# A change to a kernel

A Trainium2 kernel in raw Bass. Each change is traced through the code before it is run; then its result is given, and at the end why.

## The inputs

From the reference program:

~~~python
kernel_name = 'mk_gnn_preln_d1_gnn_r8_954763'
_drawn_inputs = setup_inputs
def setup_inputs(seed: int=0):
    np.random.seed(seed)
    _w = jnp.asarray
    def _rec_inputs():
        import jax
        import jax.numpy as jnp
        _gk = jax.random.key(seed)
        x = -0.000202 + 1 * jax.random.normal(jax.random.fold_in(_gk, 1), (12500, 128), jnp.float32)
        src = jax.random.randint(jax.random.fold_in(_gk, 2), (400000,), 0, 12500, jnp.int32)
        dst = jax.random.randint(jax.random.fold_in(_gk, 3), (400000,), 0, 12500, jnp.int32)
        _o = jnp.argsort(dst, stable=True)
        src = src[_o]
        dst = dst[_o]
        return (x, src, dst)
    x, src, dst = _rec_inputs()
    def _L0_gnn_setup():
        import jax, jax.numpy as jnp
        import numpy as np
        N_NODES = 6250
        N_EDGES = 100000
        DIM = 128
        BN_EPS = 1e-05
        key = jax.random.key(seed)
        ks = jax.random.split(key, 12)
        d = DIM
        s = 1.0 / np.sqrt(d)
        x = jax.random.normal(ks[0], (N_NODES, d), dtype=jnp.float32)
        edge_index = jax.random.randint(ks[1], (2, N_EDGES), 0, N_NODES, dtype=jnp.int64)
        W_msg = jax.random.uniform(ks[2], (d, d), jnp.float32, -s, s)
        b_msg = jax.random.uniform(ks[3], (d,), jnp.float32, -s, s)
        sa = 1.0 / np.sqrt(2 * d)
        W_att = jax.random.uniform(ks[4], (2 * d, 1), jnp.float32, -sa, sa)
        b_att = jax.random.uniform(ks[5], (1,), jnp.float32, -sa, sa)
        W_ih = jax.random.uniform(ks[6], (3 * d, d), jnp.float32, -s, s)
        b_ih = jax.random.uniform(ks[7], (3 * d,), jnp.float32, -s, s)
        W_hh = jax.random.uniform(ks[8], (3 * d, d), jnp.float32, -s, s)
        b_hh = jax.random.uniform(ks[9], (3 * d,), jnp.float32, -s, s)
        gamma = jnp.ones((d,), jnp.float32)
        beta = jnp.zeros((d,), jnp.float32)
        return {'x': x, 'edge_index': edge_index, 'W_msg': W_msg, 'b_msg': b_msg, 'W_att': W_att, 'b_att': b_att, 'W_ih': W_ih, 'b_ih': b_ih, 'W_hh': W_hh, 'b_hh': b_hh, 'gamma': gamma, 'beta': beta}
    _L0_gnn_all = _L0_gnn_setup()
    _L0_gnn_in = {k: v for k, v in _L0_gnn_all.items() if k in ('W_msg', 'b_msg', 'W_att', 'b_att', 'W_ih', 'b_ih', 'W_hh', 'b_hh', 'gamma', 'beta')}
    del _L0_gnn_all
    return {'x': x, 'src': src, 'dst': dst, 'L0_gnn_W_msg': _L0_gnn_in['W_msg'], 'L0_gnn_b_msg': _L0_gnn_in['b_msg'], 'L0_gnn_W_att': _L0_gnn_in['W_att'], 'L0_gnn_b_att': _L0_gnn_in['b_att'], 'L0_gnn_W_ih': _L0_gnn_in['W_ih'], 'L0_gnn_b_ih': _L0_gnn_in['b_ih'], 'L0_gnn_W_hh': _L0_gnn_in['W_hh'], 'L0_gnn_b_hh': _L0_gnn_in['b_hh'], 'L0_gnn_gamma': _L0_gnn_in['gamma'], 'L0_gnn_beta': _L0_gnn_in['beta']}
def setup_inputs(seed=0):
    import zlib
    import numpy as np
    out = dict(_drawn_inputs(seed))
    spreads = {'L0_gnn_gamma': (1.0, 0.2), 'L0_gnn_beta': (0.0, 0.1)}
    factors = {'L0_gnn_b_ih': 4.688, 'L0_gnn_b_hh': 4.889}
    for name, (base, spread) in spreads.items():
        noise = np.random.default_rng([zlib.crc32(name.encode()), seed]).standard_normal(out[name].shape)
        drawn = base * np.exp(spread * noise) if base else spread * noise
        out[name] = jnp.asarray(drawn.astype(out[name].dtype))
    for name, factor in factors.items():
        out[name] = (out[name] * factor).astype(out[name].dtype)
    return out
~~~

## The kernel

This version passes the check below. Parts that the changes do not touch are left out, as marked.

~~~python
from contextlib import ExitStack
import concourse.bass as bass
from concourse import mybir
F32 = mybir.dt.float32
BF16 = mybir.dt.bfloat16
I32 = mybir.dt.int32
U32 = mybir.dt.uint32
ALU = mybir.AluOpType
ACT = mybir.ActivationFunctionType
AX_X = mybir.AxisListType.X
ENGINE = mybir.EngineType
P = 128
CHUNK = 512
TPC = CHUNK // P
EPS = 1e-5
BLOCKS = 52
UNITS = BLOCKS + 1
STEPS_U = 40
SET = 40
GROUP = 10
GROUPS_S = SET // GROUP
SPARSE = 1480
SETS = SPARSE // SET
GROUPS = SPARSE // GROUP
LAST_TILES = 10
WIN = 64
PAIR = 2
PAIRS_B = P // PAIR
BATCH = 8
BEATS = PAIRS_B // BATCH
PER_BEAT = STEPS_U // BEATS
PARTS = 36
PARTS_AT = 3
DENSE_AT = 7
# ... lines 35 to 45 stand in the diff
ZEROED = 384
STEP = 128
BOUNDED = "node ids: 0 to the number of nodes by their definition, then held at the first dense node"
def first_tile(u):
    return (SPARSE - LAST_TILES) * u // BLOCKS if u <= BLOCKS else SPARSE
def tiles_before(u, s):
    n = first_tile(u + 1) - first_tile(u)
    return first_tile(u) + (min(s, n) if u == BLOCKS else s * n // STEPS_U)
def tile_at(u, s):
    t = tiles_before(u, s)
    return t if tiles_before(u, s + 1) > t else None
def tile_behind(u, s, lag):
    t = SPARSE - LAST_TILES + s if u == BLOCKS else tile_at(u, s)
    return t - lag if t is not None and lag <= t < SPARSE + lag else None
def groups_before(u, s):
    return GROUPS if u == BLOCKS and s > LAST_TILES + GROUP_LAG else max(0, tiles_before(u, s) - GROUP_LAG - 1) // GROUP
def groups_needed(j):
    return min(GROUPS, 16 * (j // 5) + (6, 9, 12, 15, 18)[j % 5])
def gru_jobs(steps):
    jobs, at, gathered = [], {}, 0
    for u in range(UNITS):
        for slot, s in enumerate(GRU_AT):
            if slot in ((4,) if u == BLOCKS else (1, 3)):
                continue
            ready = sum(1 for j in range(gathered, steps) if groups_needed(j) <= groups_before(u, s))
            if slot == 0 and u >= 2:
                job = ("dense", u - 2)
# ... lines 73 to 88 left out
def tiles_of(width):
    return [(j, min(P, width - j * P)) for j in range(-(-width // P))]
def wait_reuse(engine, semaphore, times):
    if not (isinstance(times, int) and times <= 0):
        engine.wait_ge(semaphore, times)
def gnn_program(nc, x, src, dst, W_msg, b_msg, W_att, b_att, W_ih, b_ih, W_hh, b_hh, gamma, beta, out):
    NODES, D = x.shape
    EDGES = src.shape[0]
    assert D == P and EDGES % P == 0
    TILES = EDGES // P
    ROW = D + 1
    WIDE = D + 2
    HI = -(-NODES // P)
    CHUNKS = -(-NODES // CHUNK)
    LAST = NODES - (CHUNKS - 1) * CHUNK
    D0 = NODES - BLOCKS * P
    GEDGES = GROUP * P
    GROWS = GROUPS // 2
# ... lines 107 to 120 left out
    assert TILES % 2 == 1 and SPARSE < TILES and FINE <= P and GROWS <= P and HI <= P and 5 * GROWS <= 512 and KEYS <= 256
    assert SPARSE % SET == 0 and GROUPS % 2 == 0 and DENSE_AT + PARTS < STEPS_U + 4 and PARTS_AT + PARTS < STEPS_U and SETS > 2 and TILES % 16 == 5
    assert B_FIRST < HI and first_tile(1) >= GATES_EARLY and ZEROED <= D0 and -(-STEPS // 5) <= WIN and all(
        groups_needed(j) <= GROUPS for j in range(STEPS))
# ... lines 125 to 128 left out
    idx_dram = nc.dram_tensor("sparse_src", (P, SPARSE), U32, kind="Internal").ap()
    rel_dram = nc.dram_tensor("sparse_dst", (P, SPARSE), F32, kind="Internal").ap()
# ... lines 131 to 133 left out
    slow_agg = nc.dram_tensor("slow_agg", (NODES, D), F32, kind="Internal").ap()
    b_row = b_dram.rearrange("(o n) -> o n", o=1)
    b_col = b_dram.rearrange("(n o) -> n o", o=1)
    def width_of(c):
        return LAST if c == CHUNKS - 1 else CHUNK
    with ExitStack() as ctx:
        def sb(name, shape, dt=F32):
            return ctx.enter_context(nc.sbuf_tensor(name, shape, dt))
        def sem(name):
            return ctx.enter_context(nc.semaphore(name))
# ... lines 144 to 146 left out
        A_W = HI * P
        A1_AT, A0_AT = AGG_W, AGG_W + A_W
        M_AT = A0_AT + A_W
# ... lines 150 to 153 left out
        LN_AT, KEY_AT = (A0_AT, A1_AT) if BLOCKS % 2 else (A1_AT, A0_AT)
        a_buf = [part(at, A_W).rearrange("p (h d) -> p h d", d=P) for at in (LN_AT, KEY_AT)]
        m_all = part(M_AT, HI * WIDE).rearrange("p (h d) -> p h d", d=WIDE)
        spot = [LN_AT]
        def place(width, rows=P):
            spot[0] += width
            return part(spot[0] - width, width, rows)
        xbuf = place(4 * CHUNK).rearrange("p (b t d) -> p b t d", b=4, d=P)
        src_rows = place(2 * GEDGES, GROWS)
        dst_rows = place(2 * GEDGES, GROWS)
        idx_cols = place(SPARSE)
# ... lines 165 to 178 left out
        zbuf = place(2 * CHUNK).rearrange("p (b t d) -> p b t d", b=2, d=P)
        rel_cols = place(SPARSE)
        assert spot[0] <= KEY_AT + A_W
        spot[0] = ZEROED
        lo_out = [place(QHALF * P // 2) for _ in range(2)]
        key_out = [place(QHALF * P) for _ in range(2)]
        b_turned = [place(P, rows) for rows in (B_FIRST, HI - B_FIRST)]
        stats = place(48).rearrange("p (b t s) -> p b t s", b=2, t=TPC)
        mv = place(16).rearrange("p (b t s) -> p b t s", b=2, t=TPC)
        std = place(8).rearrange("p (b t) -> p b t", b=2)
        rstd = place(8).rearrange("p (b t) -> p b t", b=2)
        q_at = place(QCOLS)
        q_row = place(QCOLS)
        q_tile = place(QCOLS)
        q_cnt = place(QCOLS)
        q_first = place(QCOLS)
        q_idx = place(QCOLS)
        q_tmp = place(QCOLS)
        assert spot[0] <= AGG_W
        X_AT = up(NODES, P)
        x_again = part(X_AT, HI * P).rearrange("p (t d) -> p t d", d=P)
        X_EARLY = (A0_AT - X_AT) // CHUNK
        X_DMAS = CHUNKS - 1 + len(tiles_of(LAST))
# ... lines 202 to 230 left out
        group_at = sb("group_at", [1, GROUPS], I32)
# ... lines 232 to 239 left out
        row_ring = sb("row_ring", [P, ROWS_RING, ROW])
        gate_ring = sb("gate_ring", [P, GATES_RING, WIN])
        lo_hot = sb("lo_hot", [P, 2, BATCH // 2, P, 2], BF16)
        key_hot = sb("key_hot", [P, 2, BATCH, HI, 2], BF16)
        h_blk = sb("h_blk", [P, 2, P])
        n_blk = sb("n_blk", [P, P])
        z_blk = sb("z_blk", [P, P])
        agg_blk = sb("agg_blk", [P, P])
# ... lines 248 to 253 stand in the diff
            return ps[:, 2 * (q % 2) + j // 2, (j % 2) * 256:(j % 2) * 256 + KEYS].rearrange("p (h w) -> p h w", w=2)
        def ps_quad(q):
            return ps[:, 2 * (q % 2):2 * (q % 2) + 2, :].rearrange("p b (t k) -> p (b t) k", t=2)[:, :, 0:KEYS].rearrange(
                "p t (h w) -> p h t w", w=2)
        def turn_bank(e):
            return 6 + e % 2 if e < 11 else e % 2 if e < TURNED else (AM_BANK, GRU_BANK)[e % 2]
        def gru_sums(w):
            return [ps[:, GRU_BANK, g * P:g * P + w] for g in range(4)]
# ... lines 262 to 265 left out
        waits_passed = sem("waits_passed")
        coarse_loaded = sem("coarse_loaded")
        coarse_cast = sem("coarse_cast")
        coarse_spread = sem("coarse_spread")
        starts_stored = sem("starts_stored")
        sparse_loaded = sem("sparse_loaded")
        bases_loaded = sem("bases_loaded")
        x_loaded = sems("x_loaded", 4)
        stats_done = sem("stats_done")
        mv_done = sem("mv_done")
        std_done = sem("std_done")
        rstd_done = sem("rstd_done")
        z_done = sem("z_done")
        z_turned = sem("z_turned")
        h_done = sem("h_done")
        rows_summed = sem("rows_summed")
        rows_done = sem("rows_done")
        table_stored = sem("table_stored")
        h_stored = sems("h_stored", 2)
        line = sem("dve_line")
        rows_found = sem("rows_found")
        tiles_found = sem("tiles_found")
        firsts_found = sem("firsts_found")
        near_gathered = sems("near_gathered", 2)
# ... lines 290 to 311 left out
        gates_ready = sem("gates_ready")
# ... lines 313 to 319 left out
        block_parts = sem("block_parts")
        block_kept = sem("block_kept")
# ... lines 322 to 405 left out
        def _(sp):
            def load_x(c):
                wait_reuse(sp, z_done, c - 3)
                if width_of(c) == CHUNK:
                    sp.dma_start(xbuf[:, c % 4, :, :], x[c * CHUNK:(c + 1) * CHUNK, :].rearrange("(t p) d -> p t d", p=P)
                                 ).then_inc(x_loaded[c % 4], 16)
                else:
                    for j, n in tiles_of(LAST):
                        sp.dma_start(xbuf[0:n, c % 4, j, :], x[c * CHUNK + j * P:c * CHUNK + j * P + n, :]
                                     ).then_inc(x_loaded[c % 4], 16)
            def store_h(c):
                sp.wait_ge(h_done, c + 1)
                sp.dma_start(hT_dram[:, c * CHUNK:c * CHUNK + width_of(c)], hbuf[:, c % 2, 0:width_of(c)]
                             ).then_inc(h_stored[c % 2], 16)
            def store_rows(c):
                sp.wait_ge(rows_done, c + 1)
                if width_of(c) == CHUNK:
                    sp.dma_start(table[c * CHUNK:(c + 1) * CHUNK, :].rearrange("(t p) d -> p t d", p=P),
                                 m_all[:, c * TPC:(c + 1) * TPC, 0:ROW]).then_inc(table_stored, 16)
                else:
                    for j, n in tiles_of(LAST):
                        sp.dma_start(table[c * CHUNK + j * P:c * CHUNK + j * P + n, :],
                                     m_all[0:n, c * TPC + j, 0:ROW]).then_inc(table_stored, 16)
# ... lines 429 to 466 left out
            sp.dma_start(w_table[:, 0:D], W_msg).then_inc(table_consts, 16)
            sp.dma_start(w_table[:, D:ROW], W_att[0:D, :]).then_inc(table_consts, 16)
            sp.dma_start(w_table[:, ROW:WIDE], W_att[D:2 * D, :]).then_inc(table_consts, 16)
            sp.dma_start(b_table[:, 0:D], b_msg.rearrange("(o d) -> o d", o=1).broadcast_to((P, D))).then_inc(table_consts, 16)
# ... lines 471 to 474 left out
            for c in range(CHUNKS + 3):
                if 4 <= c + 3 and c + 3 < CHUNKS and c:
                    load_x(c + 3)
                if 0 <= c - 2 < CHUNKS:
                    store_h(c - 2)
                if 0 <= c - 3 < CHUNKS:
# ... lines 481 to 501 left out
            for c in range(2):
                sp.wait_ge(h_stored[c], 16 * ((CHUNKS + 1 - c) // 2))
# ... lines 504 to 507 left out
            def x_rows(c):
                return x[c * CHUNK:(c + 1) * CHUNK, :].rearrange("(p t) d -> p t d", t=TPC)
            def load_x_again(c):
                if width_of(c) == CHUNK:
                    sp.dma_start(x_again[:, c * TPC:(c + 1) * TPC, :], x_rows(c)).then_inc(x_back, 16)
                else:
                    for j, n in tiles_of(LAST):
                        sp.dma_start(x_again[0:n, c * TPC + j, :], x[c * CHUNK + j * P:c * CHUNK + j * P + n, :]
                                     ).then_inc(x_back, 16)
            for u in range(UNITS):
                if u == BLOCKS:
                    sp.wait_ge(block_parts, PARTS * (BLOCKS - 1))
                    sp.dma_start(part(D0 + P, (BLOCKS - 3) * P), hn_dram[:, P:(BLOCKS - 2) * P]).then_inc(new_back, 16)
                    for c in range(X_EARLY):
                        load_x_again(c)
                if u and u + 1 < BLOCKS:
                    sp.wait_ge(pairs_built, u * (2 * BEATS))
                    load_keys(u + 1)
                if u + 2 < BLOCKS:
                    sp.wait_ge(gates_dense, u + 1)
                    load_score(u + 2)
                for s in range(STEPS_U):
                    t = tile_at(u, s)
                    if t is not None and t % SET == 0 and t and t // SET + 1 < SETS:
                        sp.wait_ge(tiles_summed, t)
                        load_set(t // SET + 1)
                    k = job_at(u, s, NEW_AT)
                    if k is not None:
                        after_new(k)
            sp.wait_ge(groups_added, GROUPS)
            sp.dma_start(part(D0, P), hn_dram[:, 0:P]).then_inc(new_back, 16)
            sp.wait_ge(block_parts, PARTS * BLOCKS)
            for c in range(X_EARLY, CHUNKS):
                load_x_again(c)
            with if_slow(sp, ENGINE.SP):
# ... lines 543 to 562 left out
                def slow_step(k, at, w, dense):
                    wait_reuse(sp, slow_new, k)
                    sp.sem_inc(waits_passed, 1)
                    if dense is not None:
# ... lines 567 to 570 left out
                    if dense is not None:
# ... lines 572 to 584 left out
            for c in range(CHUNKS):
                sp.wait_ge(o_done, c + 1)
                if width_of(c) == CHUNK:
                    sp.dma_start(out[c * CHUNK:(c + 1) * CHUNK, :].rearrange("(p t) d -> p t d", t=TPC),
                                 x_again[:, c * TPC:(c + 1) * TPC, :]).then_inc(o_stored, 16)
                else:
                    for j, n in tiles_of(LAST):
                        sp.dma_start(out[c * CHUNK + j * P:c * CHUNK + j * P + n, :], x_again[0:n, c * TPC + j, :]
                                     ).then_inc(o_stored, 16)
            sp.wait_ge(o_stored, 16 * (CHUNKS - 1 + len(tiles_of(LAST))))
        @block.gpsimd
        def _(pool):
            nc.gpsimd.memset(ones, 1.0).then_inc(ones_made, 1)
            nc.gpsimd.memset(eps[:, :], EPS).then_inc(consts_made, 1)
            nc.gpsimd.memset(b_table[:, D:ROW], 0.0).then_inc(consts_made, 1)
# ... lines 600 to 608 left out
            nc.gpsimd.memset(m_all[:, HI - 1, :], 0.0).then_inc(consts_made, 1)
# ... lines 610 to 638 left out
            pool.wait_ge(table_stored, 16 * (CHUNKS - 1 + len(tiles_of(LAST))))
            for t in range(SPARSE):
# ... lines 641 to 667 left out
        def _(act):
            def keep_edges(e):
                act.wait_ge(edges_turned, e + 1)
                bank = turn_bank(e)
                if e < 8:
                    c, j = e % 4 // 2, 5 * (e % 2)
                    cols = (idx_cols.bitcast(U32) if e < 4 else rel_cols)[:, c * GROWS * GROUP:(c + 1) * GROWS * GROUP]
                    nc.scalar.copy(cols.rearrange("e (p j) -> e j p", j=GROUP)[:, j:j + 5, :],
                                   ps[:, bank, 0:5 * GROWS].rearrange("e (j p) -> e j p", p=GROWS)).then_inc(edges_kept, 1)
                elif e < 10:
                    g = 3 * (e - 8)
                    nc.scalar.copy(gates[:, g:g + 3, :], ps[:, bank, 0:3 * P].rearrange("p (g d) -> p g d", d=P)
                                   ).then_inc(edges_kept, 1)
                elif e < 12:
                    rows = (B_FIRST, HI - B_FIRST)[e - 10]
                    nc.scalar.copy(b_turned[e - 10], ps[0:rows, bank, 0:P]).then_inc(edges_kept, 1)
                else:
# ... lines 685 to 687 left out
                    if (e - 12) % (2 * TURNS) < TURNS:
                        nc.scalar.copy(lo_out[half].bitcast(BF16)[:, cols], ps[:, bank, 0:n * P]).then_inc(edges_kept, 1)
                    else:
                        nc.scalar.copy(key_out[half].bitcast(BF16).rearrange("e (t w) -> e t w", w=2)[:, cols, :],
                                       ps[:, bank, 0:n * P].unsqueeze(2).broadcast_to((P, n * P, 2))).then_inc(edges_kept, 1)
# ... lines 693 to 705 left out
            for c in range(CHUNKS + 2):
                if 0 <= c - 2 < CHUNKS:
                    d, w = c - 2, width_of(c - 2)
                    act.wait_ge(z_turned, d + 1)
                    wait_reuse(act, h_stored[d % 2], 16 * (d // 2))
                    wait_reuse(act, rows_summed, d - 1)
                    nc.scalar.activation(hbuf[:, d % 2, 0:w], ps[:, d % 2, 0:w], ACT.Relu).then_inc(h_done, 1)
                if c < CHUNKS:
                    n = len(tiles_of(width_of(c)))
                    act.wait_ge(mv_done, c + 1)
                    wait_reuse(act, rstd_done, c - 1)
                    nc.scalar.activation(std[:, c % 2, 0:n], mv[:, c % 2, 0:n, 1], ACT.Sqrt, bias=eps[:, 0:1]
                                         ).then_inc(std_done, 1)
                if c == 1:
                    for rows, edges in ((src_rows, src), (dst_rows, dst)):
                        act.dma_start(rows.bitcast(I32).rearrange("g (c e) -> g c e", c=2),
                                      edges[0:GROUPS * GEDGES].rearrange("(c g e) -> g c e", c=2, e=GEDGES)
                                      ).then_inc(sparse_loaded, 16)
                if c == 2:
                    firsts = dst[0:GROUPS * GEDGES].rearrange("(o g e) -> o g e", o=1, e=GEDGES)[:, :, 0]
                    even = GROUPS - GROUPS % 16
                    with nc.allow_non_contiguous_dma(reason="one destination per group of tiles"):
                        act.dma_start(group_at[:, 0:even], firsts[:, 0:even]).then_inc(bases_loaded, 16)
                        act.dma_start(group_at[:, even:GROUPS], firsts[:, even:GROUPS]).then_inc(bases_loaded, 16)
                    act.dma_start(bad_all[:, :], dst[GROUPS * GEDGES:GROUPS * GEDGES + 1].rearrange("(o e) -> o e", o=1)
# ... lines 731 to 748 left out
            def gate(t):
# ... lines 750 to 753 left out
                nc.scalar.activation(gate_ring[:, t % GATES_RING, :], set_win[:, t // SET % 2, t % SET // GROUP, :], ACT.Sigmoid,
                                     bias=row_ring[:, t % ROWS_RING, D:ROW]).then_inc(gates_ready, 1)
            def dense_gate(b, h):
                return nc.scalar.activation(a_buf[b % 2][:, h, :], set_score[:, b % 2, :], ACT.Sigmoid, bias=m_all[:, h, D:ROW])
            def gru_rz(k, w):
                act.wait_ge(gru_summed, k + 1)
                wait_reuse(act, new_done, k)
                nc.scalar.activation(n_blk[:, 0:w], gru_sums(w)[0], ACT.Sigmoid, bias=b_rz[:, 0:1])
                nc.scalar.activation(z_blk[:, 0:w], gru_sums(w)[1], ACT.Sigmoid, bias=b_rz[:, 1:2]).then_inc(rz_done, 1)
            def gru_n(k, w):
                act.wait_ge(u_done, k + 1)
                nc.scalar.activation(n_blk[:, 0:w], n_blk[:, 0:w], ACT.Tanh, bias=b_gates[:, 2:3]).then_inc(n_done, 1)
# ... lines 766 to 768 left out
            for h in range(HI):
# ... lines 770 to 773 left out
                if h == HI - 10:
                    for i in range(2):
                        act.wait_ge(h_stored[i], 16 * ((CHUNKS + 1 - i) // 2))
                last = dense_gate(0, h)
                if h >= HI - 6 * GATES_EARLY and (HI - 1 - h) % 6 == 0:
                    gate(GATES_EARLY - 1 - (HI - 1 - h) // 6)
            last.then_inc(gates_dense, 1)
# ... lines 781 to 783 left out
            for u in range(UNITS):
                for s in range(STEPS_U):
                    t = tile_at(u, s)
                    if t is not None and t >= GATES_EARLY:
                        gate(t)
                    b, i = dense_at(u, s)
                    if 0 < b < BLOCKS and i < PARTS:
# ... lines 791 to 794 left out
                        for h in slices_of(i, HI):
                            last = dense_gate(b, h)
                        if i == PARTS - 1:
                            last.then_inc(gates_dense, 1)
                    k = job_at(u, s, RZ_AT)
                    if k is not None:
                        gru_rz(k, nodes_of(k)[1])
                    k = job_at(u, s, N_AT)
                    if k is not None:
# ... lines 804 to 807 left out
            with if_slow(act, ENGINE.Activation):
                def slow_tile(q, par):
                    act.wait_ge(slow_rows[par], q * 16 + 16)
                    act.wait_ge(slow_scores[par], q * 16 + 16)
                    nc.scalar.activation(s_att, s_row[:, D:ROW], ACT.Sigmoid, bias=s_score).then_inc(slow_att, 1)
                all_slow_tiles(act, slow_tile)
                def slow_step(k, w):
                    act.wait_ge(slow_sums, k + 1)
                    nc.scalar.activation(n_blk[:, 0:w], gru_sums(w)[0], ACT.Sigmoid, bias=b_rz[:, 0:1])
                    nc.scalar.activation(z_blk[:, 0:w], gru_sums(w)[1], ACT.Sigmoid, bias=b_rz[:, 1:2]
                                         ).then_inc(slow_rz, 1)
                    act.wait_ge(slow_u, k + 1)
                    nc.scalar.activation(n_blk[:, 0:w], n_blk[:, 0:w], ACT.Tanh, bias=b_gates[:, 2:3]).then_inc(slow_n, 1)
# ... lines 821 to 828 left out
            nc.scalar.activation(bn[:, 0:1], bn_mv[:, 1:2], ACT.Sqrt, bias=eps[:, 0:1]).then_inc(bn_std, 1)
            act.wait_ge(bn_line, 5)
            act.wait_ge(new_back, 32)
            for c in range(CHUNKS):
                w = width_of(c)
                y = part(c * CHUNK, w)
                nc.scalar.activation(y, y, ACT.Identity, bias=bn[:, 3:4], scale=bn[:, 2:3]).then_inc(y_done, 1)
        @block.vector
        def _(dve):
# ... lines 838 to 849 left out
            def find_rows():
                below = cmps[:, 0:QCOLS * COARSE].rearrange("p (c r) -> p c r", r=COARSE)
                dve.wait_ge(coarse_spread, 1)
                link(nc.vector.tensor_tensor(below, ps[:, 7, 0:COARSE].unsqueeze(1).broadcast_to((P, QCOLS, COARSE)),
# ... lines 854 to 862 left out
            def find_tiles(half):
# ... lines 864 to 866 left out
                link(nc.vector.scalar_tensor_tensor(out=q_tile[:, cols], in0=q_row[:, cols], scalar=float(FINE),
                                                    in1=q_tmp[:, cols], op0=ALU.mult, op1=ALU.add))
                nc.vector.tensor_copy(q_idx.bitcast(U32)[:, cols], q_tile[:, cols]).then_inc(tiles_found, 1)
            def find_firsts(half):
                dve.wait_ge(tile_gathered[half], 16 * len(HALVES[half]))
                cols = count_below(half, wins[half], P)
                link(nc.vector.scalar_tensor_tensor(out=q_first[:, cols], in0=q_tile[:, cols], scalar=float(P),
                                                    in1=q_cnt[:, cols], op0=ALU.mult, op1=ALU.add))
                nc.vector.tensor_scalar(q_idx.bitcast(U32)[:, cols], q_first[:, cols], float(EDGES - P), None, ALU.min
                                        ).then_inc(firsts_found, 1)
            def make_keys(half):
# ... lines 878 to 885 left out
                link(nc.vector.tensor_tensor(w, grid(wins[half].bitcast(I32), half, P), at(q_at[:, cols], P), ALU.subtract))
                nc.vector.tensor_scalar(q_cnt[:, cols], q_first[:, cols], float(EDGES - P), None, ALU.is_lt)
                link(nc.vector.tensor_scalar(q_tmp[:, cols], w[:, :, P - 1], float(PAIR), None, ALU.is_lt))
                link(nc.vector.tensor_tensor(q_tmp[:, cols], q_tmp[:, cols], q_cnt[:, cols], ALU.mult))
                nc.vector.tensor_reduce(bad[:, half:half + 1], q_tmp[:, cols], AX_X, ALU.add)
                link(nc.vector.scalar_tensor_tensor(out=window, in0=cmps[:, 0:n], scalar=1.0, in1=cmps[:, 0:n],
                                                    op0=ALU.subtract, op1=ALU.mult))
                link(nc.vector.tensor_tensor(cmps[:, 0:n], cmps[:, 0:n], his.bitcast(I32)[:, 0:n], ALU.add))
                nc.vector.scalar_tensor_tensor(out=window, in0=window, scalar=200.0, in1=cmps[:, 0:n],
                                               op0=ALU.mult, op1=ALU.add).then_inc(key_made, 1)
                dve.wait_ge(key_made, half + 1)
            def sparse_windows():
# ... lines 898 to 900 left out
                first, last, late = (n_blk[0:GROWS, 2 * i:2 * i + 2] for i in range(3))
                nc.vector.tensor_scalar(first, rows[:, :, 0], float(D0), None, ALU.min)
                link(nc.vector.tensor_scalar(last, rows[:, :, GEDGES - 1], float(D0 - 1), None, ALU.min))
                link(nc.vector.tensor_tensor(last, last, first, ALU.subtract))
                link(nc.vector.tensor_scalar(late, last, float(WIN), None, ALU.is_ge))
                nc.vector.tensor_reduce(bad[0:GROWS, 2:3], late, AX_X, ALU.add)
                for c in range(2):
                    last = nc.vector.tensor_scalar(dst_rows[:, c * GEDGES:(c + 1) * GEDGES], rows[:, c, :],
                                                   first[:, c:c + 1], None, ALU.subtract)
                last.then_inc(rel_made, 1)
# ... lines 911 to 913 left out
                for i in range(5):
                    groups = range(groups_needed(i), GROUPS, 16)
# ... lines 916 to 918 left out
                    link(nc.vector.tensor_scalar(done, lane[0:1, 0:n], 5.0 * STEP, (i + 1.0) * STEP, ALU.mult, ALU.add))
# ... lines 920 to 925 left out
                nc.vector.tensor_reduce(bad[0:1, 5:6], wide, AX_X, ALU.add)
                nc.vector.tensor_scalar(group_at[:, 0:GROUPS_S], group_at[:, 0:GROUPS_S], ZEROED - WIN, None, ALU.min
                                        ).then_inc(bases_made, 1)
            dve.wait_ge(coarse_loaded, 16)
            nc.vector.tensor_copy(coarse, coarse_i).then_inc(coarse_cast, 1)
            dve.wait_ge(consts_made, 10)
            find_rows()
            for c in range(CHUNKS + 3):
                if c < CHUNKS:
                    tiles, r = tiles_of(width_of(c)), c % 2
                    dve.wait_ge(x_loaded[c % 4], 16 * (c // 4 + (1 if width_of(c) == CHUNK else len(tiles))))
                    for j, n in tiles:
                        last = nc.vector.bn_stats(stats[0:n, r, j, :], xbuf[0:n, c % 4, j, :])
                    last.then_inc(stats_done, 1)
                    dve.wait_ge(stats_done, c + 1)
                    for j, n in tiles:
                        last = nc.vector.bn_aggr(mv[0:n, r, j, :], stats[0:n, r, j, :])
                    last.then_inc(mv_done, 1)
                if 0 <= c - 1 < CHUNKS:
                    d, r, tiles = c - 1, (c - 1) % 2, tiles_of(width_of(c - 1))
                    dve.wait_ge(std_done, d + 1)
                    nc.vector.reciprocal(rstd[:, r, 0:len(tiles)], std[:, r, 0:len(tiles)]).then_inc(rstd_done, 1)
                    dve.wait_ge(rstd_done, d + 1)
                    wait_reuse(dve, z_turned, d - 1)
                    for j, n in tiles:
                        last = nc.vector.tensor_scalar(zbuf[0:n, r, j, :], xbuf[0:n, d % 4, j, :],
                                                       mv[0:n, r, j, 0:1], rstd[0:n, r, j:j + 1],
                                                       ALU.subtract, ALU.mult)
                    last.then_inc(z_done, 1)
                if 0 <= c - 3 < CHUNKS:
                    d, r = c - 3, (c - 3) % 2
                    if d == 0:
                        dve.wait_ge(table_consts, 16 * 5)
                    dve.wait_ge(rows_summed, d + 1)
                    if width_of(d) == CHUNK:
                        for half in range(2):
                            last = nc.vector.tensor_tensor(
                                m_all[:, d * TPC + 2 * half:d * TPC + 2 * half + 2, :],
                                ps[:, 2 + 2 * r + half, :].rearrange("p (t d) -> p t d", t=2)[:, :, 0:WIDE],
                                b_table.unsqueeze(1).broadcast_to((P, 2, WIDE)), ALU.add)
                    else:
                        for j, n in tiles_of(LAST):
                            last = nc.vector.tensor_tensor(m_all[0:n, d * TPC + j, :], ps_rows(r, j)[0:n, :],
                                                           b_table[0:n, :], ALU.add)
                    last.then_inc(rows_done, 1)
# ... lines 971 to 988 left out
            def key_hots(b, batch, half):
                tiles = slice(half * (BATCH // 2), (half + 1) * (BATCH // 2))
                first = 2 * (batch * BATCH + tiles.start)
                return nc.vector.tensor_tensor(
                    key_hot[:, batch % 2, tiles, :, :],
# ... lines 994 to 999 left out
            def mask(t):
                dve.wait_ge(gates_ready, t + 1)
                hot = gate_ring[:, t % GATES_RING, :]
                nc.vector.scalar_tensor_tensor(out=hot, in0=lane[:, :], scalar=set_rel[:, t // SET % 2, t % SET:t % SET + 1],
                                               in1=hot, op0=ALU.is_equal, op1=ALU.mult).then_inc(masks_ready, 1)
            def add_group(g, base):
                dve.wait_ge(tiles_summed, g * GROUP + GROUP)
                wait_reuse(dve, groups_added, g)
                window = agg[:, bass.ds(base, WIN)]
                nc.vector.tensor_tensor(window, ps[:, SP_BANK + g % 2, 0:WIN], window, ALU.add).then_inc(groups_added, 1)
            def keep_pairs(b, q):
                if q == 0:
                    dve.wait_ge(gates_dense, b + 1)
                dve.wait_ge(pairs_built, b * (2 * BEATS) + (q + 1))
                a = a_buf[b % 2][:, :, q * BATCH:(q + 1) * BATCH].rearrange("p h (t w) -> p h t w", w=2)
                nc.vector.tensor_tensor(a, ps_quad(q), a, ALU.mult).then_inc(pairs_kept, 1)
            def keep_block(b):
# ... lines 1017 to 1023 stand in the diff
                nc.vector.scalar_tensor_tensor(out=t, in0=gru_sums(w)[3], scalar=b_gates[:, 5:6], in1=t,
                                               op0=ALU.add, op1=ALU.mult).then_inc(gru_line, 1)
                dve.wait_ge(gru_line, k * 4 + 1)
                nc.vector.tensor_tensor(t, gru_sums(w)[2], t, ALU.add).then_inc(u_done, 1)
            def gru_new(k, w, new, entry):
                dve.wait_ge(n_done, k + 1)
                h = h_blk[:, k % 2, 0:w]
                nc.vector.tensor_tensor(h, h, n_blk[:, 0:w], ALU.subtract).then_inc(gru_line, 1)
                dve.wait_ge(gru_line, k * 4 + 2)
                nc.vector.tensor_tensor(h, z_blk[:, 0:w], h, ALU.mult).then_inc(gru_line, 1)
# ... lines 1034 to 1042 left out
            for u in range(UNITS):
                builds = u < BLOCKS
                for s in range(STEPS_U):
                    beat, i = s // PER_BEAT, s % PER_BEAT
                    t = tile_at(u, s)
                    if t is not None:
                        if t % SET == 0:
                            set_ready(dve, t // SET)
                            g = max(0, t // GROUP - 1)
                            bases = dict(enumerate(group_bases(g, GROUPS_S - (t == 0), ENGINE.DVE), g))
                        if t % GROUP == GROUP_LAG and t > GROUP:
                            add_group(t // GROUP - 1, bases[t // GROUP - 1])
                    t = tile_behind(u, s, MASK_LAG)
                    if t is not None:
                        mask(t)
# ... lines 1058 to 1065 stand in the diff
                        keep_pairs(u - 1, 2 * BEATS - 1)
                    if builds and i in (0, 2, 3) and next_batch(u, beat):
                        b, batch = next_batch(u, beat)
                        if i == 0:
                            if batch == 0:
                                keys_ready(dve, b)
                            wait_reuse(dve, pairs_built, u * (2 * BEATS) + 2 * beat)
                            lo_hots(b, batch)
                        elif i == 2:
                            key_hots(b, batch, 0)
                        else:
# ... lines 1077 to 1082 stand in the diff
                    k = job_at(u, s, NEW_AT)
                    if k is not None:
                        gru_new(k, nodes_of(k)[1], new_at(k), entry_of(k))
                    if u == 0 and s == 20:
                        dve.wait_ge(bad_summed, 1)
                        nc.vector.tensor_copy(bad_all[:, :], ps[0:1, 7, 0:1]).then_inc(bad_known, 1)
                    if u == 0 and STEPS_U - 8 <= s < STEPS_U:
                        if s == STEPS_U - 8:
# ... lines 1091 to 1099 left out
            keep_block(BLOCKS - 1)
# ... lines 1101 to 1103 left out
            with if_slow(dve, ENGINE.DVE):
                nc.vector.memset(s_zero, 0.0).then_inc(slow_zeroed, 1)
                def slow_tile(q, par):
# ... lines 1107 to 1116 left out
                    nc.vector.tensor_scalar(s_msg, s_row[:, 0:D], s_att, None, ALU.mult).then_inc(slow_msg, 1)
                    dve.wait_ge(slow_summed, t + 1)
                    dve.wait_ge(slow_aggs[par], q * 16 + 16)
                    nc.vector.tensor_tensor(s_new, ps[:, SP_BANK, 0:P], s_agg, ALU.add).then_inc(slow_made, 1)
                all_slow_tiles(dve, slow_tile)
                def slow_step(k, w, new, entry):
                    dve.wait_ge(slow_turned, k + 1)
                    nc.vector.tensor_copy(agg_blk[:, 0:w], ps[:, SP_BANK, 0:w]).then_inc(slow_kept, 1)
                    dve.wait_ge(slow_rz, k + 1)
                    t = n_blk[:, 0:w]
                    nc.vector.scalar_tensor_tensor(out=t, in0=gru_sums(w)[3], scalar=b_gates[:, 5:6], in1=t,
                                                   op0=ALU.add, op1=ALU.mult).then_inc(slow_line, 1)
# ... lines 1129 to 1131 left out
                    nc.vector.tensor_tensor(s_h[:, 0:w], s_h[:, 0:w], t, ALU.subtract).then_inc(slow_line, 1)
                    dve.wait_ge(slow_line, k * 4 + (TILES + 2))
                    nc.vector.tensor_tensor(s_h[:, 0:w], z_blk[:, 0:w], s_h[:, 0:w], ALU.mult).then_inc(slow_line, 1)
# ... lines 1135 to 1152 left out
            nc.vector.tensor_tensor(bn[:, 2:3], bn[:, 1:2], gamma_c[:, :], ALU.mult).then_inc(bn_line, 1)
            dve.wait_ge(bn_line, 3)
            nc.vector.tensor_tensor(bn[:, 3:4], bn_mv[:, 0:1], bn[:, 2:3], ALU.mult).then_inc(bn_line, 1)
            dve.wait_ge(bn_line, 4)
            nc.vector.tensor_tensor(bn[:, 3:4], beta_c[:, :], bn[:, 3:4], ALU.subtract).then_inc(bn_line, 1)
            dve.wait_ge(x_back, 16 * X_DMAS)
            for c in range(CHUNKS):
                dve.wait_ge(y_turned, c + 1)
                if width_of(c) == CHUNK:
                    there = x_again[:, c * TPC:(c + 1) * TPC, :]
                    last = nc.vector.tensor_tensor(there, ps[:, c % 4, :].rearrange("p (t d) -> p t d", d=D), there, ALU.add)
                else:
                    for j, n in tiles_of(LAST):
                        there = x_again[0:n, c * TPC + j, :]
                        last = nc.vector.tensor_tensor(there, ps[0:n, c % 4, j * P:(j + 1) * P], there, ALU.add)
                last.then_inc(o_done, 1)
        @block.tensor
        def _(pe):
            def turn_edges(e):
                bank = turn_bank(e)
                wait_reuse(pe, edges_kept, e - 1)
                if e < 8:
# ... lines 1175 to 1177 left out
                    for i in range(5):
                        at = c * GEDGES + (j + i) * P
                        last = nc.tensor.transpose(ps[:, bank, i * GROWS:(i + 1) * GROWS], rows[:, at:at + P],
                                                   ident[0:GROWS, 0:GROWS])
                elif e < 10:
                    pe.wait_ge(gru_consts, 16 * 10)
                    for i in range(3):
                        last = nc.tensor.transpose(ps[:, bank, i * P:(i + 1) * P], gates_nat[:, 3 * (e - 8) + i, :],
                                                   ident[:, :])
                elif e < 12:
                    hs = (slice(0, B_FIRST), slice(B_FIRST, HI))[e - 10]
                    pe.wait_ge(rows_done, -(-hs.stop // TPC))
                    last = nc.tensor.transpose(ps[0:hs.stop - hs.start, bank, 0:P], m_all[:, hs, ROW], ident[:, :])
                else:
# ... lines 1192 to 1195 left out
                    for i in range(min(4, len(HALVES[half]) - 4 * g)):
                        last = nc.tensor.transpose(ps[:, bank, i * P:(i + 1) * P],
                                                   rows[:, (4 * g + i) * P:(4 * g + i + 1) * P], ident[:, :])
                last.then_inc(edges_turned, 1)
            pe.wait_ge(coarse_cast, 1)
            pe.wait_ge(ones_made, 1)
            nc.tensor.matmul(ps[:, 7, 0:COARSE], ones[0:1, :], coarse, start=True, stop=True).then_inc(coarse_spread, 1)
            pe.wait_ge(consts_made, 10)
            for c in range(CHUNKS + 2):
                if 0 <= c - 1 < CHUNKS:
                    d, r = c - 1, (c - 1) % 2
                    pe.wait_ge(z_done, d + 1)
                    wait_reuse(pe, h_done, d - 1)
                    for j, n in tiles_of(width_of(d)):
                        last = nc.tensor.transpose(ps[:, r, j * P:j * P + n], zbuf[0:n, r, j, :], ident[0:n, 0:n])
                    last.then_inc(z_turned, 1)
                if 0 <= c - 2 < CHUNKS:
# ... lines 1213 to 1217 left out
                    for j, n in tiles_of(width_of(d)):
                        last = nc.tensor.matmul(ps_rows(r, j)[0:n, :], hbuf[:, r, j * P:j * P + n], w_table,
                                                start=True, stop=True)
                    last.then_inc(rows_summed, 1)
# ... lines 1222 to 1231 left out
            def scatter(t):
                g = t // GROUP
                pe.wait_ge(masks_ready, t + 1)
                if t % GROUP == 0:
                    wait_reuse(pe, groups_added, g - 1)
                nc.tensor.matmul(ps[:, SP_BANK + g % 2, 0:WIN], row_ring[:, t % ROWS_RING, 0:D],
                                 gate_ring[:, t % GATES_RING, :], start=t % GROUP == 0, stop=t % GROUP == GROUP - 1
                                 ).then_inc(tiles_summed, 1)
            def build(b, q):
                batch = q // 2
                pe.wait_ge(hots_ready, b * BEATS + batch + 1)
                wait_reuse(pe, pairs_kept, b * (2 * BEATS) + (q - 1))
                for j in range(4):
                    t = 4 * (q % 2) + j
                    last = nc.tensor.matmul(ps_pairs(q, j), lo_hot[:, batch % 2, t // 2, :, t % 2], key_hot[:, batch % 2, t, :, :],
# ... lines 1247 to 1253 stand in the diff
                for g, both in enumerate(rz_sums):
                    nc.tensor.matmul(both, gates[:, 3 + g, :], h, start=True, stop=False)
                    nc.tensor.matmul(both, gates[:, g, :], a, start=False, stop=True)
                nc.tensor.matmul(h_n, gates[:, 5, :], h, start=True, stop=True)
                return nc.tensor.matmul(i_n, gates[:, 2, :], a, start=True, stop=True)
            def gru(k):
                kind, i = JOBS[k]
                at, w = nodes_of(k)
                pe.wait_ge(h_loaded[k % 2], 16 * (k // 2 + 1))
                wait_reuse(pe, u_done, k)
                if kind == "dense":
                    pe.wait_ge(block_kept, i + 1)
                    a = agg_blk[:, :]
                else:
                    pe.wait_ge(groups_added, groups_needed(i))
                    a = agg[:, at:at + w]
                gru_sum(gru_sums(w), w, a, h_blk[:, k % 2, 0:w]).then_inc(gru_summed, 1)
            for u in range(UNITS):
                for s in range(STEPS_U):
                    t = tile_behind(u, s, SCATTER_LAG)
                    if t is not None:
                        scatter(t)
                    if u < BLOCKS and s % PER_BEAT in (0, 2):
# ... lines 1277 to 1283 stand in the diff
                        last.then_inc(block_parts, 1)
                    k = job_at(u, s, GRU_AT)
                    if k is not None:
                        gru(k)
                    if u == 0 and 2 <= s < 2 + 2 * TURNS:
                        turn_edges(s - 2 + TURNED)
                    if u == 0 and s == 12:
                        pe.wait_ge(bad_counted, 1)
                        pe.wait_ge(edges_kept, ALL_TURNED)
                        nc.tensor.matmul(ps[:, 7, 0:1], ones, bad_row[:, :], start=True, stop=True).then_inc(bad_summed, 1)
# ... lines 1294 to 1297 left out
            with if_slow(pe, ENGINE.PE):
                def slow_tile(q, par):
                    pe.wait_ge(slow_msg, 2 * q + (par + 1))
                    nc.tensor.matmul(ps[:, SP_BANK, 0:P], s_same, s_msg, start=True, stop=True).then_inc(slow_summed, 1)
                all_slow_tiles(pe, slow_tile)
                def slow_step(k, w):
                    pe.wait_ge(slow_nodes, 32 * k + 32)
                    nc.tensor.transpose(ps[:, SP_BANK, 0:w], s_nodes[0:w, :], ident_end[0:w, 0:w]).then_inc(slow_turned, 1)
                    pe.wait_ge(slow_kept, k + 1)
                    gru_sum(gru_sums(w), w, agg_blk[:, 0:w], s_h[:, 0:w]).then_inc(slow_sums, 1)
# ... lines 1308 to 1313 left out
            for c in range(CHUNKS):
                pe.wait_ge(y_done, c + 1)
                wait_reuse(pe, o_done, c - 3)
                for j, n in tiles_of(width_of(c)):
                    if width_of(c) == CHUNK:
# ... lines 1319 to 1321 left out
                    last = nc.tensor.transpose(ps[0:n, c % 4, j * P:(j + 1) * P], turned, ident_end)
                last.then_inc(y_turned, 1)
# ... lines 1324 to 1341 left out
~~~

## The check

Each version is built for the chip and then run in the instruction-level simulator with its race detector on. The run must end, and the outputs must be finite and agree with the reference within bounds. A version can fail by a data race, a semaphore race, a deadlock, NaN or inf, wrong values, a read of memory that it has not written, or a refusal by the build. The simulator fills memory that was never written with NaN and refuses most reads of bytes that still belong to an earlier tile.

## Change 1, to the kernel above

~~~diff
--- before.py
+++ after.py
@@ -35,11 +35,12 @@
 MASK_LAG = 2
 SCATTER_LAG = 4
 GROUP_LAG = 5
-GRU_AT = (2, 10, 18, 26, 33)
-RZ_AT = (8, 16, 23, 32, 39)
-U_AT = (10, 18, 25, 34, 40)
-N_AT = (13, 21, 28, 37, 43)
-NEW_AT = (15, 23, 30, 39, 45)
+GRU_AT = (8, 15, 21, 28, 34)
+RZ_AT = tuple(s + 6 for s in GRU_AT)
+U_AT = tuple(s + 9 for s in GRU_AT)
+N_AT = tuple(s + 11 for s in GRU_AT)
+NEW_AT = tuple(s + 14 for s in GRU_AT)
+KEEP_AT = 6
 ROWS_RING = 16
 GATES_RING = 14
 GATES_EARLY = 8
@@ -248,6 +249,8 @@
         bn_all = sb("bn_all", [P, BLOCKS + STEPS, 6])
         ps = ctx.enter_context(nc.psum_tensor("ps", [P, 8, 512], F32))
         AM_BANK, SP_BANK, GRU_BANK = 4, 5, 7
+        def ps_block(b):
+            return ps[:, AM_BANK, b % 2 * P:b % 2 * P + P]
         def ps_rows(b, j):
             return ps[:, 2 + 2 * b + j // 2, (j % 2) * 256:(j % 2) * 256 + WIDE]
         def ps_pairs(q, j):
@@ -1017,7 +1020,7 @@
                 dve.wait_ge(block_parts, b * PARTS + PARTS)
                 if ("dense", b - 1) in JOBS:
                     dve.wait_ge(gru_summed, JOBS.index(("dense", b - 1)) + 1)
-                nc.vector.tensor_copy(agg_blk[:, :], ps[:, AM_BANK, 0:P]).then_inc(block_kept, 1)
+                nc.vector.tensor_copy(agg_blk[:, :], ps_block(b)).then_inc(block_kept, 1)
             def gru_u(k, w):
                 dve.wait_ge(rz_done, k + 1)
                 t = n_blk[:, 0:w]
@@ -1058,8 +1061,6 @@
                     if u == BLOCKS and s == LAST_TILES + GROUP_LAG:
                         bases = dict(enumerate(group_bases(GROUPS - 1, 1, ENGINE.DVE), GROUPS - 1))
                         add_group(GROUPS - 1, bases[GROUPS - 1])
-                    if s == 1 and u > 1:
-                        keep_block(u - 2)
                     if i == 1 and beat and builds:
                         keep_pairs(u, 2 * beat - 1)
                     if s == 1 and u:
@@ -1077,6 +1078,8 @@
                             key_hots(b, batch, 1).then_inc(hots_ready, 1)
                     if i == 4 and builds:
                         keep_pairs(u, 2 * beat)
+                    if s == KEEP_AT and u > 1:
+                        keep_block(u - 2)
                     k = job_at(u, s, U_AT)
                     if k is not None:
                         gru_u(k, nodes_of(k)[1])
@@ -1247,7 +1250,7 @@
                                             start=True, stop=True)
                 last.then_inc(pairs_built, 1)
             def block_part(b, h):
-                return nc.tensor.matmul(ps[:, AM_BANK, 0:P], m_all[:, h, 0:D], a_buf[b % 2][:, h, :],
+                return nc.tensor.matmul(ps_block(b), m_all[:, h, 0:D], a_buf[b % 2][:, h, :],
                                         start=h == 0, stop=h == HI - 1)
             def gru_sum(total, w, a, h):
                 *rz_sums, i_n, h_n = total
@@ -1277,7 +1280,7 @@
                         build(u, 2 * (s // PER_BEAT) + (s % PER_BEAT) // 2)
                     if u and s == PARTS_AT:
                         pe.wait_ge(pairs_kept, u * (2 * BEATS))
-                        wait_reuse(pe, block_kept, u - 1)
+                        wait_reuse(pe, block_kept, u - 2)
                     if u and PARTS_AT <= s < PARTS_AT + PARTS:
                         for h in slices_of(s - PARTS_AT, HI):
                             last = block_part(u - 1, h)
~~~

### Trace

1. The hunks, in order.
   - Constants: `GRU_AT` becomes (8, 15, 21, 28, 34). RZ becomes (14, 21, 27, 34, 40), U (17, 24, 30, 37, 43), N (19, 26, 32, 39, 45) and NEW (22, 29, 35, 42, 48). `KEEP_AT = 6` is added.
   - `ps_block(b)`: bank 4, columns 0..127 or 128..255, by the parity of b.
   - `keep_block`: DVE reads `ps_block(b)` instead of columns 0..127.
   - DVE loop: `keep_block(u - 2)` moves from s == 1 to s == 6, behind `keep_pairs`.
   - `block_part`: PE accumulates in `ps_block(b)`.
   - PE loop: the wait at `PARTS_AT` drops from `block_kept >= u - 1` to `block_kept >= u - 2`.

2. Shapes and legality. `b % 2 * P:b % 2 * P + P` is 0:128 or 128:256, fp32. Both lie in the 2 KiB bank 4, on all 128 partitions. Matmul output and VectorE read are legal there. No allocation grows.

3. Is the reused half protected? At u, PE writes block u-1 into half (u-1)%2, last used by block u-3. `block_kept >= u - 2` means that keeps 0..u-3 are done. For u=3, block 2 enters half 0, and the wait is for 1, the keep of block 0. For u=52, block 51 enters half 1 and waits for 50, the keep of block 49. For u=1 and u=2 the argument is -1 and 0, so `wait_reuse` emits nothing. Blocks 0 and 1 use different halves. The byte-level reuse is covered.

4. Does `start=h == 0` of the next block damage the previous half? The Trainium skill's PSUM page says that the first flag clears written-bits over the whole bank on the touched quadrants, leaving the data. Block u-2 had all 36 parts issued in unit u-1 (s = 3..38) before block u-1 starts in unit u, and PE matmuls complete in program order. No open accumulation is cut, and the data remains readable. Values are not harmed by the flag itself.

5. Is the keep ordered against PE's use of the other half? Take u=2.
   - DVE at s=1 does `keep_pairs(1, 15)`, bringing `pairs_kept` to 32. At s=6 it does `keep_block(0)`, waiting for `block_parts >= 36`.
   - PE at s=3 waits for `pairs_kept >= 32` and for nothing on `block_kept`. It then issues `block_part(1, h)` into bank 4, columns 128..255.
   - `block_parts >= 36` was met at the end of unit 1, so it does not hold DVE until block 1 is finished. The `("dense", b - 1)` clause does not apply for b=0.
   - Between s=3 and s=6 DVE performs hot builds and, at i == 4, `keep_pairs(2, 0)`. That needs `pairs_built` of 33, given by PE's build at s=0. After it comes the copy from bank 4, columns 0..127.
   
   Nothing makes DVE's copy finish before PE's first matmul of block 1, and nothing makes PE pause during the copy.

6. Might a later wait order them indirectly? PE's build at s=5 is `build(2, 2)`, which waits for `hots_ready` and for `pairs_kept >= 33`, so it can wait for DVE's s=4. The keep comes after that on DVE, so this wait is no fence for it. PE then issues parts at s=5, 6 and 7. At s=7 `build(2, 3)` waits for `pairs_kept >= 34`, which DVE gives at its s=6 (i == 1), before `keep_block` in the same step. PE's first wait on the keep is in `gru(k)` at s=8 for the dense job, `block_kept >= i + 1`. By then parts of s=3..7 are issued, so that wait comes too late.

7. A middle trip, u=26: PE waits for `block_kept >= 24` and writes block 25 in half 1. DVE keeps block 24 from half 0 once `block_parts >= 900`. The clause `gru_summed` for dense 23 refers to a matmul group of unit 25, already past. The same overlap stands. At u=52, keep(50) from half 0 overlaps block 51 in half 1.

8. Is disjoint columns enough? The PSUM page of the Trainium skill states that TensorE writing while VectorE reads the same bank and 32-partition quadrant collides, disjoint columns included, and that software must guard by bank. Both accesses span partitions 0..127 of bank 4. Removing the old `block_kept >= u - 1` removed exactly that guard: previously keep(u-2) preceded every part of block u-1.

9. Do the later GRU times deadlock? GRU slot 0 at s=8 waits for the keep at s=6, which needs only earlier PE work. The printed filter skips slots 1 and 3 outside the last unit, so jobs are 13, 13 and 14 steps apart. RZ of slot 2 (27) follows NEW of slot 0 (22). In the last unit RZ of slot 1 (21) waits for NEW of slot 0 (DVE s=22). DVE needs N at ACT s=19, already issued, so no cycle appears.

10. Does a job fall off the end? Slot 3 in the last unit would have NEW at 42, beyond `range(STEPS_U)`, where it used to be 39. Sparse job 45 needs 148 groups, available for s > 15, hence slot 2 at 21 with NEW at 35. Job 44 needs 146, and slot 1 at 15 offers (1480-6)//10 = 147. Slot 3 then seems unneeded, but the rest of `gru_jobs` and `job_at` is left out, so this stays undecided.

11. `agg_blk`: keep(b) overwrites it only after `gru_summed` of dense b-1, so that reuse holds with the new times.

12. Weighing. Byte reuse, written-bits and `agg_blk` are covered. A possible missing last NEW rests on unseen lines and would act only in the last unit. The unguarded pair in bank 4, PE `block_part(u - 1, h)` against DVE `keep_block(u - 2)`, exists from u=2 on and is met first. The forecast is a reported PSUM bank conflict, under data race.

Verdict before the run: it fails with a data race (chance of passing: 14 in 100).

### Result

The version failed with a data race.

~~~text
PsumBankConflict: PSUM bank conflict (core 0): DVE READ(ps) and the earlier PE WRITE(ps) both use PSUM bank 4, partitions 0-31, and nothing orders them: the earlier instruction is PE instruction #592 and engine DVE is only synchronized with PE instructions through #586.
Prior Instruction I-31675 :  PE Matmult out=[dt.float32@ps_set+2176:[[4096, 128], [1, 128]]] in=[dt.float32@big_set+18964:[[43736, 128], [1, 128]], dt.float32@big_set+31516:[[43736, 128], [1, 128]]] start_tensor_calc=False stop_tensor_calc=False tile_size=(128, 128) tile_position=(0, 0)  update:S[block_parts]++1
Current Instruction I-21699 : DVE TensorCopy wait:S[block_parts]>=36 out=[dt.float32@agg_blk_set:[[128, 128], [1, 128]]] in=[dt.float32@ps_set+2048:[[4096, 128], [1, 128]]]  update:S[block_kept]++1
  F
~~~

## Trying a fix

Steps 5 and 8 found this: PE #592 is `block_part(1, h)` at bank 4 offset 2176, DVE I-21699 is `keep_block(0)` at 2048, and DVE knows PE only through #586. Restoring `block_kept >= u - 1` also needs an earlier keep, or unit 22 deadlocks.

~~~diff
--- before.py
+++ after.py
@@ -41,5 +41,5 @@
 N_AT = tuple(s + 11 for s in GRU_AT)
 NEW_AT = tuple(s + 14 for s in GRU_AT)
-KEEP_AT = 6
+KEEP_AT = 4
 ROWS_RING = 16
 GATES_RING = 14
@@ -1281,5 +1281,5 @@
                     if u and s == PARTS_AT:
                         pe.wait_ge(pairs_kept, u * (2 * BEATS))
-                        wait_reuse(pe, block_kept, u - 2)
+                        wait_reuse(pe, block_kept, u - 1)
                     if u and PARTS_AT <= s < PARTS_AT + PARTS:
                         for h in slices_of(s - PARTS_AT, HI):
~~~

The copy of block u-2 now completes before PE's first part of block u-1. At step 6 of unit 22, `add_group(61)` needs tile 619, which PE scatters at step 4, behind its wait at step 3; a keep at step 6 would close a cycle. Through step 4 DVE needs only PE work from before that wait. The later GRU times remain, and the last unit's unseen job list is the main remaining risk. Chance of passing: 84 in 100.

The patched version passed the check.

The run confirms that the restored wait with `KEEP_AT = 4` closes the conflict in bank 4 and ends; the patched version was not run on a chip. The patch cures the fault and keeps the later GRU times. It gives up the overlap of PE's parts with the keep, so the halves of `ps_block` no longer buy it. The restored wait with a keep at step 6 was not run, so the deadlock in unit 22 rests on the printed arithmetic.

## Why change 1 failed

The deciding rule is in the Trainium skill's PSUM page: TensorE writes and VectorE reads must be ordered by bank and 32-partition quadrant, whatever the columns. Before the change, `wait_reuse(pe, block_kept, u - 1)` did that, and the keep at s == 1 let PE pass it. On a chip, the page's measurements show such a pair, overlapping in time at disjoint columns, raising `PSUM_COLLISION` with wrong data read.

The trace in hindsight. The forecast was right. Steps 5 and 6 decided it, and step 8 supplied the bank rule. Steps 9 and 10 lean on left-out parts of `gru_jobs` and `job_at`; the patched version keeps all five GRU tuples and passed, so the later times neither deadlock nor lose a last NEW that the outputs need. Step 8 names the lost guard, but the trace did not ask whether that guard can stand beside a keep at s=6.

To carry over. When an accumulator is double-buffered inside one PSUM bank and a reuse wait is relaxed by one block, check that the reader of one half is still ordered with the matmuls into the other half; disjoint columns do not separate two engines in a bank and quadrant. When the wait is put back, check that the reader's engine can reach its read on work that was issued before the wait.
